# Transformer layer with causal grouped-query attention and top-2 mixture of experts

A Trainium2 kernel in raw Bass, and a series of changes to it. Each change is traced through the code, then its result is given.

`build` records operations on five lanes, one per engine queue; each operation returns a token of semaphore and count, and `issue` turns the tokens into waits. The generator chains in `order` interleave layer norm, projection with rotary embedding, scores, attention, routing and part of the shared expert, choosing the next piece by estimated times. The five PSUM banks in `ring` are handed out by `take`, with `free[bank]` holding the last readers' tokens, and `PT` is a ring of three slots guarded by `pt_free`. Late in attention and after it, expert weights are loaded over the `inner` buffers, and then 47 expert tiles are gathered, multiplied and scattered with adds into `out`. A last accumulating DMA adds the second-choice half of `out` onto the first half.

## The inputs

The reference program's inputs, by name, type and shape:

~~~text
L0_attn_x: float32 [4, 512, 256]
L0_attn_Wq: float32 [256, 256]
L0_attn_Wk: float32 [64, 256]
L0_attn_Wv: float32 [64, 256]
L0_attn_Wp: float32 [256, 256]
L0_ffn_gate_w: float32 [16, 256]
L0_ffn_w_gate_up: float32 [16, 256, 352]
L0_ffn_w_down: float32 [16, 176, 256]
L0_ffn_shared_gate_up: float32 [256, 704]
L0_ffn_shared_down: float32 [352, 256]
~~~

## The kernel

This version passes the check below.

~~~python
from contextlib import ExitStack
import numpy as np
import concourse.bass as bass
from concourse import mybir
F32 = mybir.dt.float32
F32R = mybir.dt.float32r
BF16 = mybir.dt.bfloat16
I32 = mybir.dt.int32
U32 = mybir.dt.uint32
ALU = mybir.AluOpType
ACT = mybir.ActivationFunctionType
AX = mybir.AxisListType.X
P = 128
NB, T, D = 4, 512, 256
NT = NB * T // P
NE, NI, NS = 16, 176, 352
HI = NI // 2
NTILE = 2 * NB * T // P + NE - 1
CW = 256 + 64 + 64 + NE
NEG = -3.0e38
YR = 4
EPS = 1e-5
SH = (128, 128, 96)
WHEN = {}
LAT = 230
def ready(*after):
    t = 0
    for tok in after:
        if isinstance(tok, list):
            t = max(t, ready(*tok))
        else:
            t = max(t, WHEN[tok[0].name, tok[1]])
    return t
class Lane:
    def __init__(self, sem):
        self.sem, self.n, self.ops, self.t = sem, 0, [], 0
    def do(self, fn, *after, ns=100):
        self.n += 1
        self.ops.append((after, fn, self.sem, 1))
        self.t = max(self.t, ready(*after)) + ns
        WHEN[self.sem.name, self.n] = self.t + LAT
        return (self.sem, self.n)
    def dma(self, fn, count, *after, ns=60, lat=2300):
        count.n += 16
        self.ops.append((after, fn, count.sem, 16))
        self.t = max(self.t, ready(*after)) + ns
        WHEN[count.sem.name, count.n] = self.t + lat
        return (count.sem, count.n)
    def wait(self, *after):
        self.ops.append((after, None, None, 0))
    def issue(self, eng):
        reached = {}
        for after, fn, sem, inc in self.ops:
            for tok in after:
                for s, v in tok if isinstance(tok, list) else [tok]:
                    if reached.get(s.name, 0) < v:
                        eng.wait_ge(s, v)
                        reached[s.name] = v
            if fn is not None:
                fn(eng).then_inc(sem, inc)
class Count:
    def __init__(self, sem):
        self.sem, self.n = sem, 0
def build(nc, a):
    WHEN.clear()
    with ExitStack() as ctx:
        def sb(name, shape, dt, where=ctx):
            return where.enter_context(nc.sbuf_tensor("t_" + name, shape, dt))
        def sem(name):
            return ctx.enter_context(nc.semaphore("s_" + name))
        def counts(name, n):
            return [Count(sem(f"{name}{i}")) for i in range(n)]
        pe, dve, act, pool, sp = (Lane(sem(n)) for n in ("pe", "dve", "act", "pool", "sp"))
        xn_d = nc.dram_tensor("xn_d", (NB * T, D), F32).ap()
        ps = ctx.enter_context(nc.psum_tensor("ps", [P, 8, 512], F32))
        free = [[] for _ in range(8)]
        wcat = sb("wcat", [P, 2, CW], F32)
        wp = sb("wp", [P, 2, D], F32)
        wsg = sb("wsg", [P, 2, 2 * NS], F32)
        wsd = sb("wsd", [P, 3, D], F32)
        idf = sb("idf", [P, P], F32)
        idb = sb("idb", [P, P], BF16)
        idr = sb("idr", [P, P], F32R)
        cmask = sb("cmask", [P, P], BF16)
        tri = sb("tri", [P, P], BF16)
        oneb = sb("oneb", [P, P], BF16)
        cosv = sb("cosv", [P, 4, 16], F32)
        sinv = sb("sinv", [P, 4, 16], F32)
        iota = sb("iota", [P, P], F32)
        iof = sb("iof", [P, 64], F32)
        tri16 = sb("tri16", [P, NE, NE], F32)
        posc = sb("posc", [P, NTILE], F32)
        tokc = sb("tokc", [P, 2 * NT], F32)
        xnT = sb("xnT", [P, 2, NB * T], F32)
        vaug = sb("vaug", [P, NT, 4, 32], F32)
        att = sb("att", [P, NT, D], F32)
        stt = sb("stt", [P, NT, 6], F32)
        mv = sb("mv", [P, NT, 2], F32)
        ve = sb("ve", [P, NT], F32)
        sd = sb("sd", [P, NT], F32)
        r0 = sb("r0", [P, NT], F32)
        r1 = sb("r1", [P, NT], F32)
        rs = sb("rs", [P, NT], F32)
        lg = sb("lg", [P, NT, NE], F32)
        m8 = sb("m8", [P, NT, 8], F32)
        i8 = sb("i8", [P, NT, 8], U32)
        ef = sb("ef", [P, 2, NT], F32)
        zz = sb("zz", [P, NT], F32)
        rz = sb("rz", [P, NT], F32)
        e2 = sb("e2", [P, NT], F32)
        ne = sb("ne", [P, NE], F32)
        nt = sb("nt", [P, NE], F32)
        off = sb("off", [P, NE], F32)
        cend = sb("cend", [P, NE], F32)
        phf = sb("phf", [P, 2 * NT], F32)
        plf = sb("plf", [P, 2 * NT], F32)
        tokv = sb("tokv", [P, 2 * NT], F32)
        wv = sb("wv", [P, 2, NT], F32)
        gw = sb("gw", [P, 2 * NTILE], F32)
        gidx = sb("gidx", [P, NTILE], U32)
        sidx = sb("sidx", [P, NTILE], U32)
        es = sb("es", [1, NTILE], F32)
        eo = sb("eo", [1, 2, NTILE], I32)
        oT = sb("oT", [P, 2, 512], F32)
        rd = sb("rd", [P, 2, 4, 4], F32)
        mhl = sb("mhl", [P, 2, 4, 8], F32R)
        nm = sb("nm", [P, 2, 4, 4], F32)
        mT = sb("mT", [8, 2, 512], F32)
        rope = ExitStack()
        t1 = sb("t1", [P, 2, 20, 16], F32, rope)
        t2 = sb("t2", [P, 2, 20, 16], F32, rope)
        rq = sb("rq", [P, 2, 20, 16], F32, rope)
        rope.close()
        A1 = sb("A1", [P, 2, NT, NE], F32)
        Ab = sb("Ab", [P, NT, NE], BF16)
        lz = sb("lz", [P, NT, NE], F32)
        pe_ = sb("pe_", [P, NT, NE], F32)
        pq = sb("pq", [P, 2, NT, NE], F32)
        gt = sb("gt", [P, NE, NE], F32)
        early = ExitStack()
        ec = sb("ec", [1, NTILE, NE], F32, early)
        early.close()
        ohp = sb("ohp", [P, 4, P], F32)
        oht = sb("oht", [P, 4, 2 * NTILE], F32)
        ph = sb("ph", [P, 2 * NT], U32)
        pl = sb("pl", [P, 2 * NT], U32)
        posu = sb("posu", [P, 2 * NT], U32)
        posf = sb("posf", [P, 2, NT], F32)
        sg = sb("sg", [P, 2, NS], F32)
        hh = sb("hh", [P, 2, NS], F32)
        hT = sb("hT", [P, 2, 3, P], F32)
        xr = sb("xr", [P, 2, D], F32)
        aT = sb("aT", [P, 2, 2, P], F32)
        fo = sb("fo", [P, 2, D], F32)
        inner = ExitStack()
        qst = sb("qst", [P, 8, 16, 64], F32R, inner)
        kst = sb("kst", [P, 8, 4, 64], F32R, inner)
        xb = sb("xb", [P, 2, 4, D], F32, inner)
        xn = sb("xn", [P, 4, D], F32, inner)
        sq = sb("sq", [P, 3, P], F32, inner)
        QS = sb("QS", [P, 3, 4, 512], F32R, inner)
        KS = sb("KS", [P, 3, 512], F32R, inner)
        PT = sb("PT", [P, 3, 4, 512], F32, inner)
        inner.close()
        wgu = sb("wgu", [P, NE, 2, 2 * NI], F32)
        wdn = sb("wdn", [HI, NE, 2, D], F32)
        XG = 4
        xg = sb("xg", [P, XG, D], F32)
        xgT = sb("xgT", [P, 2, 2, P], F32)
        yo = sb("yo", [P, YR, D], F32)
        c_x = counts("x", 4)
        c_t = Count(sem("t"))
        c_w = Count(sem("w"))
        c_k = Count(sem("k"))
        c_l = Count(sem("l"))
        c_z = Count(sem("z"))
        c_s = Count(sem("s"))
        x_v = a["x"].rearrange("(b i p) d -> b p i d", i=4, p=P)
        ld_x = [None] * 4
        def load_x(b, *after):
            ld_x[b] = sp.dma(lambda e: e.dma_start(xb[:, b % 2, :, :], x_v[b]), c_x[b], *after)
        load_x(0)
        w_ok = sp.dma(lambda e: e.dma_start(wcat[:], a["wcat"].rearrange("(k p) n -> p k n", p=P)), c_w)
        id_ok = sp.dma(lambda e: e.dma_start(idf[:], a["idf"]), c_l)
        for t, n in ((cosv, "cosv"), (sinv, "sinv"), (sq, "sq"), (iof, "iof"), (tri16, "tri16"), (posc, "posc"), (tokc, "tokc")):
            k_ok = sp.dma(lambda e, t=t, n=n: e.dma_start(t[:], a[n]), c_k)
        load_x(1)
        xt = PT[:, 2].rearrange("p h n -> p (h n)").rearrange("p (b i d) -> p b i d", b=2, d=D)
        for b in (2, 3):
            ld_t = sp.dma(lambda e, b=b: e.dma_start(xt[:, b - 2], x_v[b]), c_t)
        sp.dma(lambda e: e.dma_start(wp[:], a["wpT"].rearrange("(k p) n -> p k n", p=P)), c_s)
        sp.dma(lambda e: e.dma_start(wsg[:], a["wsg"].rearrange("(k p) n -> p k n", p=P)), c_s)
        sp.dma(lambda e: e.dma_start(wsd[:, 0:2, :], a["wsd"][0:256, :].rearrange("(k p) n -> p k n", p=P)), c_s)
        s_ok = sp.dma(lambda e: e.dma_start(wsd[0:96, 2, :], a["wsd"][256:NS, :]), c_s)
        dve.do(lambda e: e.tensor_copy(idb[:], idf[:]), id_ok)
        idr_ok = dve.do(lambda e: e.tensor_copy(idr[:], idf[:]), id_ok)
        v_one = pool.do(lambda e: e.memset(vaug[:, :, :, 16:32], 1.0))
        b_one = pool.do(lambda e: e.memset(oneb[:], 1.0))
        sq_ok = []
        ring = [0, 1, 4, 5, 7]
        def take(bank=None):
            return bank if bank is not None else min(ring, key=lambda k: ready(free[k]))
        def at(after, bank=None):
            return lambda: max(ready(*after), ready(free[bank]) if bank is not None else
                               min(ready(free[k]) for k in ring))
        def blocked(cond, then):
            return lambda: None if cond() else then()
        def order(chains, until):
            live = [[g, next(g, "end")] for g in chains]
            need = [c for c, u in zip(live, until) if u]
            while any(c[1] != "end" for c in need):
                best = None
                for c in live:
                    t = None if c[1] == "end" else c[1]()
                    if t is not None:
                        t = max(t, pe.t + 80)
                        if best is None or t < best[0]:
                            best = (t, c)
                best[1][1] = next(best[1][0], "end")
        c_xn = counts("xn", NB)
        xn_ok = [None] * NT
        xn_wr = [None] * NB
        xT_ok = [None] * NT
        xn_read = [None] * NB
        q_read = [None] * 16
        k_read = [None] * 16
        rot_free = [None, None]
        qk_ok = [None] * NT
        v_ok = [None] * NT
        lg_ok = [None] * NT
        rq_free = [[], []]
        n_ok = [None] * NB
        def x_in(b, j):
            return xb[:, b, j, :] if b < 2 else xt[:, b - 2, j, :]
        def stats(b):
            s = slice(4 * b, 4 * b + 4)
            for j in range(4):
                st = dve.do(lambda e, j=j: e.bn_stats(out=stt[:, 4 * b + j, :], in_=x_in(b, j)), ld_x[b] if b < 2 else ld_t)
            for j in range(4):
                ag = dve.do(lambda e, j=j: e.bn_aggr(out=mv[:, 4 * b + j, :], in_=stt[:, 4 * b + j, :]), st)
            v = dve.do(lambda e: e.tensor_scalar(ve[:, s], mv[:, s, 1], EPS, None, ALU.add), ag)
            q = act.do(lambda e: e.activation(sd[:, s], ve[:, s], ACT.Sqrt), v)
            c = dve.do(lambda e: e.reciprocal(r0[:, s], sd[:, s]), q)
            c = dve.do(lambda e: e.tensor_tensor(r1[:, s], r0[:, s], r0[:, s], ALU.mult), c)
            c = dve.do(lambda e: e.tensor_tensor(r1[:, s], r1[:, s], ve[:, s], ALU.mult), c)
            c = dve.do(lambda e: e.tensor_scalar(r1[:, s], r1[:, s], -0.5, 1.5, ALU.mult, ALU.add), c)
            n_ok[b] = dve.do(lambda e: e.tensor_tensor(rs[:, s], r1[:, s], r0[:, s], ALU.mult), c)
        def norm(b):
            prior = [xn_wr[b - 1], xn_read[b - 1]] if b >= 1 else []
            for j in range(4):
                i = 4 * b + j
                xn_ok[i] = dve.do(lambda e, j=j, i=i: e.tensor_scalar(
                    xn[:, j, :], xb[:, b % 2, j, :], mv[:, i, 0:1], rs[:, i:i + 1], ALU.subtract, ALU.mult),
                    n_ok[b], ld_x[b], *prior, ns=323)
            xn_wr[b] = sp.dma(lambda e: e.dma_start(
                xn_d.rearrange("(b i p) d -> b p i d", i=4, p=P)[b], xn[:]), c_xn[b], xn_ok[4 * b + 3])
        def turn(pair, bank):
            b, j = pair // 2, 2 * (pair % 2)
            for n in range(4):
                last = pe.do(lambda e, n=n: e.transpose(
                    ps[:, bank, n * P:(n + 1) * P],
                    xn[:, j + n % 2, (n // 2) * P:(n // 2 + 1) * P], idf[:]),
                    id_ok, xn_ok[2 * pair + 1], free[bank], ns=107)
            xn_read[b] = last
            c0 = 2 * pair * P
            ok = act.do(lambda e: e.copy(xnT[:, :, c0:c0 + 2 * P],
                                         ps[:, bank, :].rearrange("p (k t) -> p k t", k=2)), last, ns=478)
            free[bank] = [ok]
            xT_ok[2 * pair] = xT_ok[2 * pair + 1] = ok
        def project(i, bank):
            for k in range(2):
                mm = pe.do(lambda e, k=k: e.matmul(ps[:, bank, 0:CW], xnT[:, k, i * P:(i + 1) * P], wcat[:, k, :],
                                                   start=k == 0, stop=k == 1), w_ok, xT_ok[i], free[bank], ns=667)
            qk = ps[:, bank, 0:320].rearrange("p (h d) -> p h d", d=16)
            s, z = i % 2, i % 8
            cs = cosv[:, i % 4, :].unsqueeze(1).broadcast_to([P, 20, 16])
            dve.do(lambda e: e.tensor_tensor(t1[:, s], qk, cs, ALU.mult), mm, k_ok, ns=402)
            for o in range(2):
                sn = sinv[:, i % 4, 8 * o:8 * o + 8].unsqueeze(1).broadcast_to([P, 20, 8])
                d = dve.do(lambda e, o=o, sn=sn: e.tensor_tensor(
                    t2[:, s, :, 8 * o:8 * o + 8], qk[:, :, 8 - 8 * o:16 - 8 * o], sn, ALU.mult), mm, ns=235)
            v_ok[i] = act.do(lambda e: e.copy(
                vaug[:, i, :, 0:16], ps[:, bank, 320:384].rearrange("p (h d) -> p h d", d=16)), d)
            lg_ok[i] = act.do(lambda e: e.copy(lg[:, i, :], ps[:, bank, 384:CW]), d)
            free[bank] = [d, lg_ok[i]]
            old = [q_read[4 * (i // 4 - 2) + 3], k_read[4 * (i // 4 - 2) + 3]] if i >= 8 else []
            c = dve.do(lambda e: e.tensor_tensor(rq[:, s], t1[:, s], t2[:, s], ALU.add), d, rq_free[s], ns=402)
            qq = qst[:, z].rearrange("p h (r d) -> p h r d", d=16)
            q2 = rq[:, s, 0:16, :].unsqueeze(2).broadcast_to([P, 16, 2, 16])
            h1 = act.do(lambda e: e.copy(qq[:, :, 0:4:2, :], q2), c, *old, ns=520)
            kk = kst[:, z].rearrange("p h (r d) -> p h r d", d=16)
            h2 = act.do(lambda e: e.copy(
                kk[:, :, 0:4:3, :], rq[:, s, 16:20, :].unsqueeze(2).broadcast_to([P, 4, 2, 16])), c, *old, ns=200)
            pool.do(lambda e: e.tensor_tensor(qq[:, :, 1:4:2, :], q2, qq[:, :, 0:4:2, :].bitcast(F32),
                                              ALU.subtract), h1, ns=1225)
            qk_ok[i] = pool.do(lambda e: e.tensor_tensor(
                kk[:, :, 1:3, :], rq[:, s, 16:20, :].unsqueeze(2).broadcast_to([P, 4, 2, 16]),
                kk[:, :, 0:1, :].bitcast(F32).broadcast_to([P, 4, 2, 16]), ALU.subtract), h2, ns=417)
            rq_free[s] = [qk_ok[i]]
        def batch(b, banks):
            if b >= 1:
                yield blocked(lambda: xn_read[b - 1] is None or n_ok[b] is None, lambda: dve.t)
                norm(b)
            for p in range(2):
                bank = banks[p] if banks else None
                yield at([xn_ok[4 * b + 2 * p + 1]], bank)
                turn(2 * b + p, take(bank))
            for j in range(4):
                bank = banks[2 + j] if banks else None
                if b >= 2:
                    yield blocked(lambda: k_read[4 * (b - 2) + 3] is None, lambda: 0)
                yield at([xT_ok[4 * b + j]], bank)
                project(4 * b + j, take(bank))
        c_m = counts("m", 3)
        c_mt = [None] * 16
        st_read = [None] * 16
        pt_free = [[], [], []]
        npt = [0]
        o_ok = [None] * 16
        att_ok = [None] * 16
        mT_free = [[], []]
        dups, nm_ok = {}, {}
        def turn_qk(u):
            b, g, r = u // 4, u % 4, u % 3
            yield blocked(lambda: qk_ok[4 * b + 3] is None or (u >= 3 and st_read[u - 3] is None), lambda: 0)
            prior = [st_read[u - 3]] if u >= 3 else []
            got = []
            for hp in range(2):
                yield at([qk_ok[4 * b + 3]])
                bk = take()
                for tb in range(4):
                    z = (4 * b + tb) % 8
                    h = 4 * g + 2 * hp
                    src = qst[:, z, h:h + 2, :].rearrange("p h r -> p (h r)")
                    last = pe.do(lambda e, src=src, tb=tb, bk=bk: e.transpose(
                        ps[:, bk, tb * P:(tb + 1) * P].bitcast(F32R), src, idr[:]),
                        qk_ok[4 * b + tb], idr_ok, free[bk], ns=55)
                if hp == 1:
                    q_read[u] = last
                c1 = act.do(lambda e, hp=hp, bk=bk: e.copy(QS[0:64, r, 2 * hp, :], ps[0:64, bk, :]),
                            last, *prior, ns=478)
                c2 = dve.do(lambda e, hp=hp, bk=bk: e.tensor_copy(QS[0:64, r, 2 * hp + 1, :], ps[64:128, bk, :]),
                            last, *prior, ns=598)
                free[bk] = [c1, c2]
                got += [c1, c2]
            yield at([qk_ok[4 * b + 3]])
            bk = take()
            for tb in range(4):
                z = (4 * b + tb) % 8
                last = pe.do(lambda e, tb=tb, z=z, bk=bk: e.transpose(
                    ps[0:64, bk, tb * P:(tb + 1) * P].bitcast(F32R), kst[:, z, g, :], idr[:]), free[bk], ns=55)
            k_read[u] = last
            c1 = act.do(lambda e, bk=bk: e.copy(KS[0:64, r, :], ps[0:64, bk, :]), last, *prior, ns=478)
            free[bk] = [c1]
            dups[u] = got + [c1]
        def scores(u):
            r, w = u % 3, u % 2
            yield blocked(lambda: u not in dups or (u >= 2 and c_mt[u - 2] is None), lambda: 0)
            for tb in range(4):
                n = (tb + 1) * P
                per = 4 // (tb + 1) if tb < 2 else 1
                for h0 in range(0, 4, per):
                    yield at(dups[u])
                    bank = take()
                    view = ps[:, bank, 0:per * n].rearrange("p (j n) -> p j n", n=n)
                    mk = cmask[:].unsqueeze(1).broadcast_to([P, per, P])
                    pe.do(lambda e, view=view, mk=mk, n=n: e.matmul(
                        view[:, :, n - P:n], idb[:], mk, start=True, stop=True, skip_group_check=True),
                        sq_ok, free[bank], ns=max(per * 55, 107))
                    for j in range(per):
                        mm = pe.do(lambda e, j=j, h0=h0, tb=tb, n=n, bank=bank: e.matmul(
                            ps[:, bank, j * n:(j + 1) * n], QS[0:64, r, h0 + j, tb * P:(tb + 1) * P], KS[0:64, r, 0:n],
                            start=False, stop=True, skip_group_check=True), dups[u], ns=max(n / 2.4, 107))
                    d = dve.do(lambda e, view=view, tb=tb, h0=h0, per=per: e.tensor_reduce(
                        out=nm[:, w, tb, h0:h0 + per], in_=view, axis=AX, op=ALU.max, negate=True), mm,
                        ns=60 + per * n)
                    free[bank] = [d]
            mr = mhl[:, w]
            c = dve.do(lambda e: e.tensor_copy(mr[:, :, 0:4], nm[:, w]), d)
            c = dve.do(lambda e: e.tensor_tensor(mr[:, :, 4:8], nm[:, w], mr[:, :, 0:4].bitcast(F32), ALU.subtract), c)
            nm_ok[u] = c
        def shift(u):
            r, w = u % 3, u % 2
            yield blocked(lambda: u not in nm_ok, lambda: 0)
            c = nm_ok[u]
            yield at([c])
            bk = take()
            for tb in range(4):
                last = pe.do(lambda e, tb=tb, bk=bk: e.transpose(
                    ps[0:8, bk, tb * P:(tb + 1) * P].bitcast(F32R), mhl[:, w, tb, :], idr[:]), c, free[bk], ns=55)
            c = dve.do(lambda e, bk=bk: e.tensor_copy(mT[:, w, :], ps[0:8, bk, :]), last, mT_free[w], ns=598)
            free[bk] = [c]
            for half in range(2):
                c_mt[u] = sp.dma(lambda e, half=half: e.dma_start(
                    QS[64 + half:65 + half, r, :, :].bitcast(F32),
                    mT[4 * half:4 * half + 4, w, :]), c_m[r], c)
            mT_free[w] = [c_mt[u]]
        sel, chunk = {}, {}
        nw = [0]
        def attend(u):
            r = u % 3
            yield blocked(lambda: c_mt[u] is None, lambda: 0)
            for sb_ in range(4):
                n = 512 - sb_ * P
                chunk[u, sb_] = cs = npt[0] % 3
                yield blocked(lambda: nw[0] < npt[0] - 2, lambda: 0)
                npt[0] += 1
                nh = (1, 1, 2, 4)[sb_]
                for h0 in range(0, 4, nh):
                    yield at([c_mt[u]])
                    bk = take()
                    for j in range(nh):
                        mm = pe.do(lambda e, j=j, bk=bk, n=n, sb_=sb_, h0=h0: e.matmul(
                            ps[:, bk, j * n:(j + 1) * n], KS[0:66, r, sb_ * P:(sb_ + 1) * P],
                            QS[0:66, r, h0 + j, sb_ * P:512], start=True, stop=True),
                            free[bk], c_mt[u], k_one[r], ns=max(n / 2.4, 107))
                    ex = act.do(lambda e, bk=bk, cs=cs, h0=h0, nh=nh, n=n: e.activation(
                        PT[:, cs, h0:h0 + nh, 0:n], ps[:, bk, 0:nh * n].rearrange("p (h n) -> p h n", n=n),
                        ACT.Exp, scale=0.25), mm, pt_free[cs], ns=60 + nh * n * 0.83)
                    free[bk] = [ex]
                sel[u, sb_] = pool.do(lambda e, cs=cs: e.affine_select(
                    out=PT[:, cs, :, 0:P], in_=PT[:, cs, :, 0:P], pattern=[[0, 4], [1, P]],
                    compare_op=ALU.is_ge, fill=0.0, base=0, channel_multiplier=-1), ex, ns=594)
            st_read[u] = mm
        def weigh(u):
            b, g = u // 4, u % 4
            yield blocked(lambda: u >= 2 and att_ok[u - 2] is None, lambda: 0)
            for sb_ in range(4):
                yield blocked(lambda: (u, sb_) not in sel, lambda: 0)
                yield at([sel[u, sb_]], 6)
                n0 = sb_ * P
                cs = chunk[u, sb_]
                for h in range(4):
                    mm = pe.do(lambda e, h=h, n0=n0, cs=cs, sb_=sb_: e.matmul(
                        ps[32 * h:32 * h + 32, 6, n0:512], vaug[:, 4 * b + sb_, g, :], PT[:, cs, h, 0:512 - n0],
                        start=sb_ == 0, stop=sb_ == 3), sel[u, sb_], v_one, v_ok[4 * b + sb_], free[6],
                        ns=(512 - n0) * 5 / 3 / 4 + 20)
                pt_free[cs] = [mm]
                nw[0] += 1
            o_ok[u] = act.do(lambda e: e.copy(oT[:, u % 2, :], ps[:, 6, :]), mm, ns=478)
            free[6] = [o_ok[u]]
        def settle(u):
            b, g, w = u // 4, u % 4, u % 2
            yield blocked(lambda: o_ok[u] is None, lambda: 0)
            yield at([o_ok[u]])
            bk = take()
            for tb in range(4):
                last = pe.do(lambda e, tb=tb: e.transpose(
                    ps[:, bk, tb * P:(tb + 1) * P], oT[:, w, tb * P:(tb + 1) * P], idf[:]), o_ok[u], free[bk], ns=107)
            v = ps[:, bk, :].rearrange("p (t h d) -> p t h d", h=4, d=32)
            c = dve.do(lambda e: e.reciprocal(rd[:, w], v[:, :, :, 16]), last, ns=165)
            c = dve.do(lambda e: e.tensor_tensor(
                att[:, 4 * b:4 * b + 4, 64 * g:64 * g + 64].rearrange("p t (h d) -> p t h d", d=16),
                v[:, :, :, 0:16], rd[:, w].unsqueeze(3).broadcast_to([P, 4, 4, 16]), ALU.mult), c, ns=335)
            free[bk] = [c]
            att_ok[u] = c
        g_ok = []
        p_ok = []
        e_ok = []
        def route():
            yield blocked(lambda: qk_ok[NT - 1] is None, lambda: dve.t)
            dve.wait(qk_ok[NT - 1], qk_ok[NT - 2])
            for i in range(NT):
                c = dve.do(lambda e, i=i: e.max(out=m8[:, i, :], in_=lg[:, i, :]), lg_ok[i])
            for i in range(NT):
                c = dve.do(lambda e, i=i: e.max_index(out=i8[:, i, :], in_max=m8[:, i, :], in_values=lg[:, i, :]), c)
            yield lambda: dve.t - 1000
            c1 = dve.do(lambda e: e.tensor_copy(ef[:, 0, :], i8[:, :, 0]), c)
            c1 = dve.do(lambda e: e.tensor_copy(ef[:, 1, :], i8[:, :, 1]), c)
            io16 = iof[:, 0:NE].unsqueeze(1).broadcast_to([P, NT, NE])
            for s in range(2):
                c = dve.do(lambda e, s=s: e.tensor_tensor(
                    A1[:, s], io16, ef[:, s, :].unsqueeze(2).broadcast_to([P, NT, NE]), ALU.is_equal), c1, k_ok)
            ab = dve.do(lambda e: e.tensor_tensor(Ab[:], A1[:, 0], A1[:, 1], ALU.add), c)
            yield lambda: dve.t - 1000
            c = dve.do(lambda e: e.tensor_tensor(
                lz[:], lg[:], m8[:, :, 0:1].broadcast_to([P, NT, NE]), ALU.subtract), c1)
            c3 = dve.do(lambda e: e.tensor_tensor(e2[:], m8[:, :, 1], m8[:, :, 0], ALU.subtract), c)
            x1 = act.do(lambda e: e.activation(lz[:], lz[:], ACT.Exp), c3)
            x2 = act.do(lambda e: e.activation(e2[:], e2[:], ACT.Exp), c3)
            c = dve.do(lambda e: e.tensor_reduce(out=zz[:], in_=lz[:], axis=AX, op=ALU.add), x1)
            c = dve.do(lambda e: e.reciprocal(rz[:], zz[:]), c)
            dve.do(lambda e: e.tensor_copy(wv[:, 0, :], rz[:]), c)
            w_ok2 = dve.do(lambda e: e.tensor_tensor(wv[:, 1, :], e2[:], rz[:], ALU.mult), c, x2)
            yield at([ab])
            rb = take()
            cb = min((k for k in ring if k != rb), key=lambda k: ready(free[k]))
            pe.do(lambda e: e.matmul(ps[:, rb, 0:256], tri[:], Ab[:].rearrange("p i e -> p (i e)"),
                                     start=True, stop=True, skip_group_check=True), ab, sq_ok, free[rb])
            for i in range(NT - 1):
                n = NT - 1 - i
                rr = pe.do(lambda e, i=i, n=n: e.matmul(
                    ps[:, rb, 16 * (i + 1):256].rearrange("p (i e) -> p i e", e=NE), oneb[:],
                    Ab[:, i:i + 1, :].broadcast_to([P, n, NE]), start=False, stop=True,
                    skip_group_check=True), b_one)
            for i in range(NT):
                nn = pe.do(lambda e, i=i: e.matmul(ps[:, cb, 0:NE], oneb[:], Ab[:, i, :],
                                                   start=i == 0, stop=i == NT - 1), free[cb])
            c = dve.do(lambda e: e.tensor_copy(ne[:], ps[:, cb, 0:NE]), nn)
            free[cb] = [c]
            c = dve.do(lambda e: e.tensor_tensor(
                gt[:], ne[:].unsqueeze(2).broadcast_to([P, NE, NE]),
                iof[:, 48:64].unsqueeze(1).broadcast_to([P, NE, NE]), ALU.is_gt), c)
            c = dve.do(lambda e: e.tensor_reduce(out=nt[:], in_=gt[:], axis=AX, op=ALU.add), c)
            c = dve.do(lambda e: e.tensor_tensor(
                gt[:], tri16[:], nt[:].unsqueeze(1).broadcast_to([P, NE, NE]), ALU.mult), c)
            c = dve.do(lambda e: e.tensor_reduce(out=off[:], in_=gt[:], axis=AX, op=ALU.add), c)
            co = dve.do(lambda e: e.tensor_tensor(cend[:], off[:], nt[:], ALU.add), c)
            c = dve.do(lambda e: e.scalar_tensor_tensor(
                out=pe_[:], in0=off[:].unsqueeze(1).broadcast_to([P, NT, NE]), scalar=128.0,
                in1=ps[:, rb, 0:256].rearrange("p (i e) -> p i e", e=NE), op0=ALU.mult, op1=ALU.add), rr, c)
            free[rb] = [c]
            for s in range(2):
                c2 = dve.do(lambda e, s=s: e.tensor_tensor(pq[:, s], A1[:, s], pe_[:], ALU.mult), c)
            for s in range(2):
                c = dve.do(lambda e, s=s: e.tensor_reduce(out=posf[:, s, :], in_=pq[:, s], axis=AX, op=ALU.add), c2)
            c = dve.do(lambda e: e.tensor_copy(posu[:], posf[:].rearrange("p s i -> p (s i)")), c)
            c1 = dve.do(lambda e: e.tensor_scalar(ph[:], posu[:], 7, None, ALU.logical_shift_right), c)
            c1 = dve.do(lambda e: e.tensor_scalar(pl[:], posu[:], 127, None, ALU.bitwise_and), c)
            c = dve.do(lambda e: e.tensor_copy(phf[:], ph[:]), c1)
            c = dve.do(lambda e: e.tensor_copy(plf[:], pl[:]), c1)
            yield lambda: dve.t - 1000
            k = dve.do(lambda e: e.tensor_tensor(
                ec[:], cend[0:1, :].unsqueeze(1).broadcast_to([1, NTILE, NE]),
                iof[0:1, 0:NTILE].unsqueeze(2).broadcast_to([1, NTILE, NE]), ALU.is_le), co)
            k = dve.do(lambda e: e.tensor_reduce(out=es[:], in_=ec[:], axis=AX, op=ALU.add), k)
            k = dve.do(lambda e: e.tensor_scalar(es[:], es[:], float(NE - 1), None, ALU.min), k)
            dve.do(lambda e: e.tensor_scalar(eo[:, 0, :], es[:], float(4 * NI), None, ALU.mult), k)
            e_ok.append(dve.do(lambda e: e.tensor_scalar(eo[:, 1, :], es[:], float(2 * D), None, ALU.mult), k))
            yield lambda: dve.t - 1000
            c4 = dve.do(lambda e: e.tensor_scalar(ph[:], posu[:], YR * P - 1, None, ALU.bitwise_and), c)
            c = dve.do(lambda e: e.tensor_copy(tokv[:], ph[:]), c4)
            c = dve.do(lambda e: e.tensor_tensor(tokv[:], tokc[:], tokv[:], ALU.subtract), c)
            used = [[], [], [], []]
            wf = wv[:].rearrange("p s i -> p (s i)")
            for n0 in range(0, 2 * NT, 2):
                yield lambda: dve.t - 1000
                d = []
                for n in (n0, n0 + 1):
                    w = n % 4
                    dve.do(lambda e, n=n, w=w: e.tensor_scalar(
                        ohp[:, w, :], iota[:], plf[:, n:n + 1], None, ALU.is_equal), c, sq_ok, used[w])
                    dve.do(lambda e, n=n, w=w: e.tensor_scalar(
                        oht[:, w, 0:NTILE], iota[:, 0:NTILE], phf[:, n:n + 1], tokv[:, n:n + 1],
                        ALU.is_equal, ALU.mult))
                    d.append(dve.do(lambda e, n=n, w=w: e.tensor_scalar(
                        oht[:, w, NTILE:], iota[:, 0:NTILE], phf[:, n:n + 1], wf[:, n:n + 1],
                        ALU.is_equal, ALU.mult), w_ok2))
                yield at(d)
                bank = take()
                for n in (n0, n0 + 1):
                    w = n % 4
                    mm = pe.do(lambda e, n=n, w=w, bank=bank: e.matmul(
                        ps[:, bank, 0:2 * NTILE], ohp[:, w, :], oht[:, w, :], start=n % 2 == 0, stop=n % 2 == 1,
                        skip_group_check=True), d[n % 2], free[bank], ns=157)
                    used[w] = [mm]
                if n0 == 0:
                    g1 = dve.do(lambda e, bank=bank: e.tensor_copy(gw[:], ps[:, bank, 0:2 * NTILE]), mm)
                else:
                    g1 = dve.do(lambda e, bank=bank: e.tensor_tensor(
                        gw[:], ps[:, bank, 0:2 * NTILE], gw[:], ALU.add), mm, g1)
                free[bank] = [g1]
            gf = gw[:, 0:NTILE]
            c = dve.do(lambda e: e.tensor_tensor(gf, gf, posc[:], ALU.add), g1)
            p_ok.append(dve.do(lambda e: e.tensor_copy(sidx[:], gf), c))
            g_ok.append(dve.do(lambda e: e.tensor_scalar(gidx[:], sidx[:], NB * T - 1, None, ALU.bitwise_and), p_ok[-1]))
        c_xr = counts("xr", 2)
        c_o = counts("o", 2)
        xr_free = [[], []]
        hh_free = [[], []]
        hT_free = [[], []]
        aT_free = [[], []]
        o_wr = [None] * NT
        def shared(i, ga, gb, hb, ab, smooth):
            w = i % 2
            yield blocked(lambda: att_ok[4 * (i // 4) + 3] is None, lambda: 0)
            ld = sp.dma(lambda e: e.dma_start(xr[:, w, :], a["x"][i * P:(i + 1) * P, :]), c_xr[w], xr_free[w])
            for half, bank in ((0, ga), (1, gb)):
                for k in range(2):
                    yield at([s_ok], bank)
                    mm = pe.do(lambda e, k=k, half=half, bank=bank: e.matmul(
                        ps[:, bank, 0:NS], xnT[:, k, i * P:(i + 1) * P], wsg[:, k, half * NS:(half + 1) * NS],
                        start=k == 0, stop=k == 1), s_ok, free[bank], ns=587)
                    if k == 1:
                        free[bank] = [mm]
            if smooth:
                si = act.do(lambda e: e.activation(sg[:, w, :], ps[:, ga, 0:NS], ACT.Tanh, scale=0.5),
                            mm, hh_free[w], ns=344)
                m1 = dve.do(lambda e: e.scalar_tensor_tensor(
                    out=sg[:, w, :], in0=sg[:, w, :], scalar=1.0, in1=ps[:, ga, 0:NS], op0=ALU.add, op1=ALU.mult),
                    si, ns=435)
                mu = dve.do(lambda e: e.scalar_tensor_tensor(
                    out=hh[:, w, :], in0=ps[:, gb, 0:NS], scalar=0.5, in1=sg[:, w, :],
                    op0=ALU.mult, op1=ALU.mult), m1, hh_free[w], ns=435)
            else:
                m1 = si = act.do(lambda e: e.activation(sg[:, w, :], ps[:, ga, 0:NS], ACT.Silu), mm, hh_free[w], ns=344)
                mu = dve.do(lambda e: e.tensor_tensor(hh[:, w, :], sg[:, w, :], ps[:, gb, 0:NS], ALU.mult),
                            si, hh_free[w], ns=435)
            free[ga], free[gb] = [m1], [mu]
            yield at([mu], hb)
            for k, n in enumerate(SH):
                last = pe.do(lambda e, k=k, n=n: e.transpose(
                    ps[0:n, hb, k * P:(k + 1) * P], hh[:, w, 128 * k:128 * k + n], idf[:]), mu, free[hb], ns=107)
            hh_free[w] = [last]
            c1 = act.do(lambda e: e.copy(hT[:, w, 0:2, :], ps[:, hb, 0:256].rearrange("p (k t) -> p k t", t=P)),
                        last, hT_free[w], ns=264)
            c1 = act.do(lambda e: e.copy(hT[0:96, w, 2, :], ps[0:96, hb, 256:384]), last, ns=158)
            free[hb] = [c1]
            yield at([att_ok[4 * (i // 4) + 3]], ab)
            for k in range(2):
                last = pe.do(lambda e, k=k: e.transpose(
                    ps[:, ab, k * P:(k + 1) * P], att[:, i, k * P:(k + 1) * P], idf[:]),
                    att_ok[4 * (i // 4) + 3], free[ab], ns=107)
            c2 = dve.do(lambda e: e.tensor_copy(aT[:, w], ps[:, ab, 0:256].rearrange("p (k t) -> p k t", t=P)),
                        last, aT_free[w], ns=331)
            for k, n in enumerate(SH):
                yield at([c1, c2], ab)
                pe.do(lambda e, k=k, n=n: e.matmul(
                    ps[:, ab, 256:512], hT[0:n, w, k, :], wsd[0:n, k, :], start=k == 0, stop=False), c1, c2, ns=427)
            for k in range(2):
                mm = pe.do(lambda e, k=k: e.matmul(ps[:, ab, 256:512], aT[:, w, k, :], wp[:, k, :],
                                                   start=False, stop=k == 1), ns=427)
            hT_free[w] = aT_free[w] = [mm]
            prior = [o_wr[i - 2]] if i >= 2 else [z_wr]
            c = dve.do(lambda e: e.tensor_tensor(fo[:, w, :], ps[:, ab, 256:512], xr[:, w, :], ALU.add),
                       mm, ld, *prior, ns=335)
            free[ab] = [c]
            xr_free[w] = [c]
            o_wr[i] = sp.dma(lambda e: e.dma_start(a["out"][i * P:(i + 1) * P, :], fo[:, w, :]), c_o[w], c)
        c_g = counts("g", XG)
        c_y = counts("y", YR)
        c_we = Count(sem("we"))
        xg_free = [[] for _ in range(XG)]
        gat = [None] * NTILE
        moe = [dict() for _ in range(NTILE)]
        y_wr = [None] * NTILE
        w_exp = []
        def load_up(*after):
            for e_ in range(NE):
                sp.dma(lambda e, e_=e_: e.dma_start(
                    wgu[:, e_], a["wgu"][e_].rearrange("(k p) n -> p k n", p=P)), c_we, *after)
        def load_down(*after):
            for e_ in range(NE):
                t = sp.dma(lambda e, e_=e_: e.dma_start(
                    wdn[:, e_], a["wdn"][e_].rearrange("(k p) n -> p k n", p=HI)), c_we, *after)
            w_exp.append(t)
        def gather(n):
            s = n % XG
            gat[n] = pool.dma(lambda e, n=n: e.indirect_dma_start(
                out=xg[:, s, :], out_offset=None, in_=xn_d,
                in_offset=bass.IndirectOffsetOnAxis(ap=gidx[:, n:n + 1], axis=0)), c_g[s], g_ok, xn_wr, xg_free[s])
        def moe_in(n):
            w, bank = n % 2, 2 + n % 2
            for k in range(2):
                last = pe.do(lambda e, k=k: e.transpose(
                    ps[:, bank, k * P:(k + 1) * P], xg[:, n % XG, k * P:(k + 1) * P], idf[:]), gat[n], free[bank])
            xg_free[n % XG] = [last]
            c = act.do(lambda e: e.copy(xgT[:, w], ps[:, bank, 0:256].rearrange("p (k t) -> p k t", t=P)), last)
            free[bank] = [c]
            moe[n]["x"] = c
        up_at = {}
        def up_load(e, n):
            return e.value_load(eo[0:1, 0, n:n + 1], min_val=0, max_val=(NE - 1) * 4 * NI)
        def moe_up(n):
            w, bank = n % 2, n % 2
            cell = {}
            def first(e):
                cell["v"] = up_at.pop(n) if n else up_load(e, n)
                return mul(e, 0)
            def mul(e, k):
                r = wgu[:].rearrange("p e k n -> p (e k n)")[:, bass.ds(cell["v"] + k * 2 * NI, 2 * NI)]
                return e.matmul(ps[:, bank, 0:2 * NI], xgT[:, w, k, :], r, start=k == 0, stop=k == 1)
            pe.do(first, e_ok, w_exp, moe[n]["x"], free[bank])
            def second(e):
                if n + 1 < NTILE:
                    up_at[n + 1] = up_load(e, n + 1)
                return mul(e, 1)
            mm = pe.do(second)
            si = act.do(lambda e: e.activation(sg[:, w, 0:NI], ps[:, bank, 0:NI], ACT.Silu), mm)
            mu = dve.do(lambda e: e.tensor_tensor(hh[:, w, 0:NI], sg[:, w, 0:NI], ps[:, bank, NI:2 * NI], ALU.mult), si)
            free[bank] = [mu]
            moe[n]["h"] = mu
        def moe_turn(n):
            w, bank = n % 2, 4 + n % 2
            for k in range(2):
                last = pe.do(lambda e, k=k: e.transpose(
                    ps[0:HI, bank, k * P:(k + 1) * P], hh[:, w, HI * k:HI * k + HI], idf[:]), moe[n]["h"], free[bank])
            c = dve.do(lambda e: e.tensor_copy(
                hT[0:HI, w, 0:2, :], ps[0:HI, bank, 0:256].rearrange("p (k t) -> p k t", t=P)), last)
            free[bank] = [c]
            moe[n]["t"] = c
        down_at = {}
        def down_load(e, n):
            return e.value_load(eo[0:1, 1, n:n + 1], min_val=0, max_val=(NE - 1) * 2 * D)
        def moe_down(n):
            w, bank, s = n % 2, 6 + n % 2, n % YR
            cell = {}
            def first(e):
                cell["v"] = down_at.pop(n) if n else down_load(e, n)
                return mul(e, 0)
            def second(e):
                if n + 1 < NTILE:
                    down_at[n + 1] = down_load(e, n + 1)
                return mul(e, 1)
            def mul(e, k):
                r = wdn[:].rearrange("p e k n -> p (e k n)")[:, bass.ds(cell["v"] + k * D, D)]
                return e.matmul(ps[:, bank, 0:D], hT[0:HI, w, k, :], r, start=k == 0, stop=k == 1)
            pe.do(first, moe[n]["t"], free[bank])
            mm = pe.do(second)
            prior = [y_wr[n - YR]] if n >= YR else []
            c = dve.do(lambda e: e.tensor_scalar(
                yo[:, s, :], ps[:, bank, 0:D], gw[:, NTILE + n:NTILE + n + 1], None, ALU.mult), mm, *prior)
            free[bank] = [c]
            moe[n]["y"] = c
        def scatter(n):
            s = n % YR
            before = [] if n else [z_wr, o_wr[NT - 1], o_wr[NT - 2]]
            y_wr[n] = pool.dma(lambda e: e.indirect_dma_start(
                out=a["out"], out_offset=bass.IndirectOffsetOnAxis(ap=sidx[:, n:n + 1], axis=0),
                in_=yo[:, s, :], in_offset=None, compute_op=ALU.add), c_y[s], p_ok, moe[n]["y"], before)
        def chain(*gens):
            for g in gens:
                yield from g
        zero_ok = pool.do(lambda e: e.memset(fo[:, 0, :], 0.0))
        z_wr = sp.dma(lambda e: e.dma_start(
            a["out"][NB * T:, :].rearrange("(i p) d -> p i d", p=P),
            fo[:, 0:1, :].broadcast_to([P, NT + YR, D])), c_z, zero_ok)
        def front():
            yield from batch(0, [7, 6, 4, 5, 0, 1])
            yield from batch(1, None)
            load_x(3, xn_ok[7])
            yield from batch(2, None)
            yield from batch(3, None)
        def shifts():
            for u in range(16):
                yield from shift(u)
            yield lambda: ready(c_mt[15])
            sp.wait(q_read[15], k_read[15], xn_ok[15], c_mt[15])
            load_up()
        EARLY = 11
        stats(0)
        norm(0)
        k_one = [dve.do(lambda e, s=s: e.memset(KS[64:66, s, :].bitcast(F32), 1.0), ns=550) for s in range(3)]
        for n, t in enumerate((cmask, tri, iota)):
            sq_ok[:] = [dve.do(lambda e, n=n, t=t: e.tensor_copy(t[:], sq[:, n, :]), k_ok)]
        load_x(2, xn_ok[3])
        for b in (1, 2, 3):
            stats(b)
        pt_free[2] = [n_ok[3]]
        order([chain(*[attend(u) for u in range(16)]), chain(*[weigh(u) for u in range(16)]),
               chain(*[settle(u) for u in range(16)]), shifts(), route(),
               chain(*[scores(u) for u in range(16)]), chain(*[turn_qk(u) for u in range(16)]), front(),
               chain(*[shared(i, 2, 3, 2, 3, True) for i in range(EARLY)])], [1] * 9)
        over = [st_read[15], q_read[15], k_read[15], *pt_free[0], *pt_free[1], *pt_free[2], xn_wr[3]]
        for lane in (sp, pool, act, dve):
            lane.wait(over)
        load_down()
        for n in range(XG):
            gather(n)
        late = [shared(i, 2 * (i % 2), 2 * (i % 2) + 1, 4 + i % 2, 6 + i % 2, False) for i in range(EARLY, NT)]
        order([chain(*late[0::2]), chain(*late[1::2])], [1, 1])
        moe_in(0)
        moe_in(1)
        for n in range(NTILE + 1):
            if n >= 1:
                moe_turn(n - 1)
            if n < NTILE:
                moe_up(n)
            if n >= 1:
                moe_down(n - 1)
                scatter(n - 1)
            if n + 2 < NTILE:
                moe_in(n + 2)
                if n + XG < NTILE:
                    gather(n + XG)
        c_f = Count(sem("f"))
        done = pool.dma(lambda e: e.dma_start(
            a["out"][0:NB * T, :].rearrange("(p i) d -> p i d", p=P),
            a["out"][NB * T:2 * NB * T, :].rearrange("(p i) d -> p i d", p=P), accum_op=ALU.add,
            max_dma_last_dim=8192), c_f, y_wr[-YR:])
        sp.wait(done)
        block = ctx.enter_context(nc.Block())
        block.sync(lambda e: sp.issue(e))
        block.gpsimd(lambda e: pool.issue(e))
        block.scalar(lambda e: act.issue(e))
        block.vector(lambda e: dve.issue(e))
        block.tensor(lambda e: pe.issue(e))
def constants():
    half = 8
    inv = (np.float32(1.0) / np.float32(10000.0) ** (np.arange(half, dtype=np.float32) / np.float32(half)))
    ang = np.arange(T, dtype=np.float32)[:, None] * inv.astype(np.float32)[None, :]
    cos, sin = np.cos(ang).astype(np.float32), np.sin(ang).astype(np.float32)
    cosv = np.concatenate([cos, cos], 1).reshape(4, P, 16).transpose(1, 0, 2)
    sinv = np.concatenate([-sin, sin], 1).reshape(4, P, 16).transpose(1, 0, 2)
    r = np.arange(P)
    iof = np.concatenate([np.arange(48), np.arange(16) * 128]).astype(np.float32)
    e = np.arange(NE)
    return {
        "idf": np.eye(P, dtype=np.float32),
        "sq": np.stack([np.where(r[None, :] > r[:, None], NEG, 0.0), r[:, None] < r[None, :],
                        np.broadcast_to(r, (P, P))], axis=1).astype(np.float32),
        "iof": np.broadcast_to(iof, (P, 64)).astype(np.float32),
        "tri16": np.broadcast_to((e[None, :] < e[:, None]), (P, NE, NE)).astype(np.float32),
        "posc": (r[:, None] + np.arange(NTILE) % YR * P + 2 * NB * T).astype(np.float32),
        "tokc": (r[:, None] + np.arange(2 * NT) * P - 2 * NB * T).astype(np.float32),
        "cosv": cosv,
        "sinv": sinv,
    }
def kernel(L0_attn_x, L0_attn_Wq, L0_attn_Wk, L0_attn_Wv, L0_attn_Wp, L0_ffn_gate_w, L0_ffn_w_gate_up,
           L0_ffn_w_down, L0_ffn_shared_gate_up, L0_ffn_shared_down):
    import concourse.bacc as bacc
    from concourse.bass_utils import run_bass_kernel_spmd
    f = np.asarray
    arrays = {
        "x": f(L0_attn_x).reshape(NB * T, D),
        "wcat": np.concatenate([f(L0_attn_Wq).T, f(L0_attn_Wk).T, f(L0_attn_Wv).T, f(L0_ffn_gate_w).T], axis=1),
        "wpT": f(L0_attn_Wp).T,
        "wgu": f(L0_ffn_w_gate_up),
        "wdn": f(L0_ffn_w_down),
        "wsg": f(L0_ffn_shared_gate_up),
        "wsd": f(L0_ffn_shared_down),
        **constants(),
    }
    nc = bacc.Bacc("TRN2", target_bir_lowering=False, num_devices=1)
    ins, aps = {}, {}
    for n, v in arrays.items():
        v = np.ascontiguousarray(v)
        ins["in_" + n] = v
        aps[n] = nc.dram_tensor("in_" + n, v.shape, mybir.dt.from_np(v.dtype), kind="ExternalInput").ap()
    aps["out"] = nc.dram_tensor("out_0", (2 * NB * T + YR * P, D), F32, kind="ExternalOutput").ap()
    build(nc, aps)
    r = run_bass_kernel_spmd(nc, [ins], core_ids=[0])
    return r.results[0]["out_0"][:NB * T].reshape(NB, T, D)
~~~

## The check

Each version is built for the chip and then run in the instruction-level simulator with its race detector on. The run must end, and the outputs must be finite and agree with the reference within bounds. A version can fail by a data race (a PSUM bank conflict among them), a semaphore race, a deadlock, NaN or inf, wrong values, a read of memory that it has not written, or a refusal by the build. The simulator fills memory that was never written with NaN and refuses most reads of bytes that still belong to an earlier tile.

## Change 1, to the kernel above

~~~diff
--- before.py
+++ after.py
@@ -366,11 +366,11 @@
                     mk = cmask[:].unsqueeze(1).broadcast_to([P, per, P])
                     pe.do(lambda e, view=view, mk=mk, n=n: e.matmul(
                         view[:, :, n - P:n], idb[:], mk, start=True, stop=True, skip_group_check=True),
-                        sq_ok, free[bank], ns=max(per * 55, 107))
+                        sq_ok, free[bank], ns=per * 55)
                     for j in range(per):
                         mm = pe.do(lambda e, j=j, h0=h0, tb=tb, n=n, bank=bank: e.matmul(
                             ps[:, bank, j * n:(j + 1) * n], QS[0:64, r, h0 + j, tb * P:(tb + 1) * P], KS[0:64, r, 0:n],
-                            start=False, stop=True, skip_group_check=True), dups[u], ns=max(n / 2.4, 107))
+                            start=False, stop=True, skip_group_check=True), dups[u], ns=n / 2.4)
                     d = dve.do(lambda e, view=view, tb=tb, h0=h0, per=per: e.tensor_reduce(
                         out=nm[:, w, tb, h0:h0 + per], in_=view, axis=AX, op=ALU.max, negate=True), mm,
                         ns=60 + per * n)
@@ -413,7 +413,7 @@
                         mm = pe.do(lambda e, j=j, bk=bk, n=n, sb_=sb_, h0=h0: e.matmul(
                             ps[:, bk, j * n:(j + 1) * n], KS[0:66, r, sb_ * P:(sb_ + 1) * P],
                             QS[0:66, r, h0 + j, sb_ * P:512], start=True, stop=True),
-                            free[bk], c_mt[u], k_one[r], ns=max(n / 2.4, 107))
+                            free[bk], c_mt[u], k_one[r], ns=n / 2.4)
                     ex = act.do(lambda e, bk=bk, cs=cs, h0=h0, nh=nh, n=n: e.activation(
                         PT[:, cs, h0:h0 + nh, 0:n], ps[:, bk, 0:nh * n].rearrange("p (h n) -> p h n", n=n),
                         ACT.Exp, scale=0.25), mm, pt_free[cs], ns=60 + nh * n * 0.83)
@@ -464,7 +464,7 @@
                 c = dve.do(lambda e, i=i: e.max(out=m8[:, i, :], in_=lg[:, i, :]), lg_ok[i])
             for i in range(NT):
                 c = dve.do(lambda e, i=i: e.max_index(out=i8[:, i, :], in_max=m8[:, i, :], in_values=lg[:, i, :]), c)
-            yield lambda: dve.t - 1000
+            yield lambda: dve.t
             c1 = dve.do(lambda e: e.tensor_copy(ef[:, 0, :], i8[:, :, 0]), c)
             c1 = dve.do(lambda e: e.tensor_copy(ef[:, 1, :], i8[:, :, 1]), c)
             io16 = iof[:, 0:NE].unsqueeze(1).broadcast_to([P, NT, NE])
~~~

The change alters time estimates in `scores` and `attend` and one resume time in `route`, which `order` and `take` use to choose emission order and PSUM banks. Two things are to be checked: whether each reuse of a `ring` bank or `PT` slot is guarded by tokens in whatever order results, and whether the `route` steps after the altered yield wait on tokens for all they read.

The `ns` values and yielded times feed `Lane.t`, `WHEN`, `order` and `take`; `issue` builds its waits from tokens alone. Each chain that uses `ring` calls `take()` after a yield and does not yield again until `free[...]` is rebound to the readers' tokens: `[d]` in `scores`, `[ex]` in `attend`, `[c]` for `rb` and `cb` in `route`. The first matmul into a bank waits on `free[bank]`, whichever bank is picked. For `PT`, chunk c passes `nw[0] < npt[0] - 2` only when chunks 0 to c−3 are weighed, so `pt_free[cs]` holds the matmul of chunk c−3 in the same one of three slots. Chunk 2 finds `n_ok[3]`, which follows the last read of `xt`.

After the altered yield, both `ef` copies wait on `c`, the sixteenth `max_index`. The `A1` compares wait on `c1` and `k_ok`, `lz` waits on `c1`, and each `lg` row was awaited through `lg_ok[i]`. Both `Exp` operations wait on `c3`. Every token belongs to an operation recorded earlier, so the waits form no circle.

Verdict: it passes the check.

Result: the version passed the check.

## Change 2, to the kernel above

~~~diff
--- before.py
+++ after.py
@@ -714,7 +714,7 @@
             moe[n]["y"] = c
         def scatter(n):
             s = n % YR
-            before = [] if n else [z_wr, o_wr[NT - 1], o_wr[NT - 2]]
+            before = [y_wr[n - 1]] if n else [z_wr, o_wr[NT - 1], o_wr[NT - 2]]
             y_wr[n] = pool.dma(lambda e: e.indirect_dma_start(
                 out=a["out"], out_offset=bass.IndirectOffsetOnAxis(ap=sidx[:, n:n + 1], axis=0),
                 in_=yo[:, s, :], in_offset=None, compute_op=ALU.add), c_y[s], p_ok, moe[n]["y"], before)
@@ -722,20 +722,22 @@
             for g in gens:
                 yield from g
         zero_ok = pool.do(lambda e: e.memset(fo[:, 0, :], 0.0))
-        z_wr = sp.dma(lambda e: e.dma_start(
-            a["out"][NB * T:, :].rearrange("(i p) d -> p i d", p=P),
-            fo[:, 0:1, :].broadcast_to([P, NT + YR, D])), c_z, zero_ok)
+        z_wr = sp.dma(lambda e: e.dma_start(a["out"][NB * T:NB * T + P, :], fo[:, 0, :]), c_z, zero_ok)
         def front():
             yield from batch(0, [7, 6, 4, 5, 0, 1])
             yield from batch(1, None)
             load_x(3, xn_ok[7])
+            yield lambda: dve.t
+            stats(2)
+            yield lambda: dve.t
+            stats(3)
             yield from batch(2, None)
             yield from batch(3, None)
         def shifts():
             for u in range(16):
                 yield from shift(u)
             yield lambda: ready(c_mt[15])
-            sp.wait(q_read[15], k_read[15], xn_ok[15], c_mt[15])
+            act.wait(q_read[15], k_read[15], xn_ok[15], c_mt[15])
             load_up()
         EARLY = 11
         stats(0)
~~~

The change serializes the scatters, shrinks the `z_wr` store to 128 rows, adds `stats(2)` and `stats(3)` calls in `front`, and moves the wait before `load_up` from `sp` to `act`. Two things are to be checked: whether every `out` row that `scatter` adds into has been written beforehand, and whether the added `stats` calls read `PT[:, 2]` while it still holds `x`, ordered against `attend`.

`out` has 4608 rows. `scatter` adds first choices into rows 0–2047, which `o_wr` stores, second choices into 2048–4095, and empty slots into 4096–4607. The new `z_wr` stores `a["out"][NB * T:NB * T + P, :]`, rows 2048–2175, so rows 2176–4607 are unwritten when the adds read them. That is a fault, but the scatters are recorded after all attention work.

`pt_free[2] = [n_ok[3]]` runs before `order` and holds the token of the first `stats(3)`. The added calls rebind `n_ok` and leave that list alone; their `bn_stats` read `xt`, which is `PT[:, 2]`, and wait only on `ld_t`. The first refills of slot 2 are chunks 2, 5 and 8, the last of these being `attend(2)` at `sb_` 0, and by then `pt_free[2]` is the `weigh` matmul of chunk 5. The `Exp` of chunk 8 waits on that and on `mm`; neither carries a token of the added `bn_stats`, so these are uncovered wherever `order` records them behind the DVE work that the two tokens and ACT's earlier waits reach back to. ACT then writes `PT[:, 2, 0, 0:512]` with no wait on the DVE read of its first 256 columns: a data race, met before any scatter.

Verdict: it fails with a data race.

Result: the version failed with a data race.

~~~text
RaceCondition: Single-core race (core 0)
WRITE(t_PT) without proper synchronization with prior op READ(t_PT) which is DVE instruction #165, but this WRITE is only synchronized with DVE instructions through #160.
Prior Instruction I-2003 : DVE BNStats out=[dt.float32@t_stt_set+48:[[96, 128], [1, 6]]] in=[dt.float32@t_PT_set+4096:[[6144, 128], [1, 256]]]  update:S[s_dve]++1
Current Instruction I-979 : ACT Activation wait:S[s_pe]>=263 out=[dt.float32@t_PT_set+4096:[[6144, 128], [1, 512]]] in=[dt.float32@ps_set:[[4096, 128], [1, 512]], 0, 0.25, 0] func=ActivationFunctionType.Exp  update:S[s_act]++1
  Fil
~~~

## Change 3, to the kernel above

~~~diff
--- before.py
+++ after.py
@@ -169,7 +169,6 @@
         xgT = sb("xgT", [P, 2, 2, P], F32)
         yo = sb("yo", [P, YR, D], F32)
         c_x = counts("x", 4)
-        c_t = Count(sem("t"))
         c_w = Count(sem("w"))
         c_k = Count(sem("k"))
         c_l = Count(sem("l"))
@@ -182,21 +181,20 @@
         load_x(0)
         w_ok = sp.dma(lambda e: e.dma_start(wcat[:], a["wcat"].rearrange("(k p) n -> p k n", p=P)), c_w)
         id_ok = sp.dma(lambda e: e.dma_start(idf[:], a["idf"]), c_l)
+        load_x(1)
         for t, n in ((cosv, "cosv"), (sinv, "sinv"), (sq, "sq"), (iof, "iof"), (tri16, "tri16"), (posc, "posc"), (tokc, "tokc")):
             k_ok = sp.dma(lambda e, t=t, n=n: e.dma_start(t[:], a[n]), c_k)
-        load_x(1)
-        xt = PT[:, 2].rearrange("p h n -> p (h n)").rearrange("p (b i d) -> p b i d", b=2, d=D)
-        for b in (2, 3):
-            ld_t = sp.dma(lambda e, b=b: e.dma_start(xt[:, b - 2], x_v[b]), c_t)
         sp.dma(lambda e: e.dma_start(wp[:], a["wpT"].rearrange("(k p) n -> p k n", p=P)), c_s)
         sp.dma(lambda e: e.dma_start(wsg[:], a["wsg"].rearrange("(k p) n -> p k n", p=P)), c_s)
         sp.dma(lambda e: e.dma_start(wsd[:, 0:2, :], a["wsd"][0:256, :].rearrange("(k p) n -> p k n", p=P)), c_s)
         s_ok = sp.dma(lambda e: e.dma_start(wsd[0:96, 2, :], a["wsd"][256:NS, :]), c_s)
         dve.do(lambda e: e.tensor_copy(idb[:], idf[:]), id_ok)
         idr_ok = dve.do(lambda e: e.tensor_copy(idr[:], idf[:]), id_ok)
+        for n, t in enumerate((cmask, tri, iota)):
+            sq_ok = dve.do(lambda e, n=n, t=t: e.tensor_copy(t[:], sq[:, n, :]), k_ok)
         v_one = pool.do(lambda e: e.memset(vaug[:, :, :, 16:32], 1.0))
         b_one = pool.do(lambda e: e.memset(oneb[:], 1.0))
-        sq_ok = []
+        k_one = [dve.do(lambda e, s=s: e.memset(KS[64:66, s, :].bitcast(F32), 1.0)) for s in range(3)]
         ring = [0, 1, 4, 5, 7]
         def take(bank=None):
             return bank if bank is not None else min(ring, key=lambda k: ready(free[k]))
@@ -230,12 +228,10 @@
         lg_ok = [None] * NT
         rq_free = [[], []]
         n_ok = [None] * NB
-        def x_in(b, j):
-            return xb[:, b, j, :] if b < 2 else xt[:, b - 2, j, :]
         def stats(b):
             s = slice(4 * b, 4 * b + 4)
             for j in range(4):
-                st = dve.do(lambda e, j=j: e.bn_stats(out=stt[:, 4 * b + j, :], in_=x_in(b, j)), ld_x[b] if b < 2 else ld_t)
+                st = dve.do(lambda e, j=j: e.bn_stats(out=stt[:, 4 * b + j, :], in_=xb[:, b % 2, j, :]), ld_x[b])
             for j in range(4):
                 ag = dve.do(lambda e, j=j: e.bn_aggr(out=mv[:, 4 * b + j, :], in_=stt[:, 4 * b + j, :]), st)
             v = dve.do(lambda e: e.tensor_scalar(ve[:, s], mv[:, s, 1], EPS, None, ALU.add), ag)
@@ -251,7 +247,7 @@
                 i = 4 * b + j
                 xn_ok[i] = dve.do(lambda e, j=j, i=i: e.tensor_scalar(
                     xn[:, j, :], xb[:, b % 2, j, :], mv[:, i, 0:1], rs[:, i:i + 1], ALU.subtract, ALU.mult),
-                    n_ok[b], ld_x[b], *prior, ns=323)
+                    n_ok[b], *prior, ns=323)
             xn_wr[b] = sp.dma(lambda e: e.dma_start(
                 xn_d.rearrange("(b i p) d -> b p i d", i=4, p=P)[b], xn[:]), c_xn[b], xn_ok[4 * b + 3])
         def turn(pair, bank):
@@ -729,6 +725,10 @@
             yield from batch(0, [7, 6, 4, 5, 0, 1])
             yield from batch(1, None)
             load_x(3, xn_ok[7])
+            yield lambda: dve.t
+            stats(2)
+            yield lambda: dve.t
+            stats(3)
             yield from batch(2, None)
             yield from batch(3, None)
         def shifts():
@@ -740,13 +740,8 @@
         EARLY = 11
         stats(0)
         norm(0)
-        k_one = [dve.do(lambda e, s=s: e.memset(KS[64:66, s, :].bitcast(F32), 1.0), ns=550) for s in range(3)]
-        for n, t in enumerate((cmask, tri, iota)):
-            sq_ok[:] = [dve.do(lambda e, n=n, t=t: e.tensor_copy(t[:], sq[:, n, :]), k_ok)]
         load_x(2, xn_ok[3])
-        for b in (1, 2, 3):
-            stats(b)
-        pt_free[2] = [n_ok[3]]
+        stats(1)
         order([chain(*[attend(u) for u in range(16)]), chain(*[weigh(u) for u in range(16)]),
                chain(*[settle(u) for u in range(16)]), shifts(), route(),
                chain(*[scores(u) for u in range(16)]), chain(*[turn_qk(u) for u in range(16)]), front(),
~~~

The change drops the `x` copy staged in `PT[:, 2]`, computes `stats(2)` and `stats(3)` from `xb` inside `front`, and moves the `KS` memsets and `sq` copies earlier. Two things are to be checked: whether `load_x(2)` and `load_x(3)` overwrite an `xb` half only after its last reader, and whether `n_ok[b]` alone orders `norm(b)` after the load of its batch.

`xb` has two halves, picked by `b % 2`. Half 0 is read for batch 0 by the four `bn_stats` of `stats(0)` and the four `tensor_scalar` of `norm(0)`, all on `dve`; `load_x(2, xn_ok[3])` waits on the last of these. Each operation adds one to the lane's semaphore and the queue is in order, so that count covers all eight reads. Half 1 is the same: `load_x(3, xn_ok[7])` stands after `batch(1, None)`, which has recorded `norm(1)`, and waits on its fourth operation.

`norm(b)` waits on `n_ok[b]`, the end of the chain `bn_stats`, `bn_aggr`, the `EPS` add, `Sqrt`, `reciprocal` and four more steps. Every `bn_stats` waits on `ld_x[b]`, the full 16 of a semaphore that `c_x` gives to this batch alone. So `n_ok[b]` implies that the load has landed. `stats(2)` and `stats(3)` follow `load_x(2, ...)` and `load_x(3, ...)` and precede `batch(2, None)`, so each token exists when it is used.

Nothing is staged in `PT[:, 2]` now, so its empty `pt_free[2]` omits no reader. `sq_ok` is the third copy's token and covers all three.

Verdict: it passes the check.

Result: the version passed the check.

## Change 4, on top of change 3

~~~diff
--- before.py
+++ after.py
@@ -710,7 +710,7 @@
             moe[n]["y"] = c
         def scatter(n):
             s = n % YR
-            before = [] if n else [z_wr, o_wr[NT - 1], o_wr[NT - 2]]
+            before = [y_wr[n - 1]] if n else [z_wr, o_wr[NT - 1], o_wr[NT - 2]]
             y_wr[n] = pool.dma(lambda e: e.indirect_dma_start(
                 out=a["out"], out_offset=bass.IndirectOffsetOnAxis(ap=sidx[:, n:n + 1], axis=0),
                 in_=yo[:, s, :], in_offset=None, compute_op=ALU.add), c_y[s], p_ok, moe[n]["y"], before)
@@ -718,9 +718,7 @@
             for g in gens:
                 yield from g
         zero_ok = pool.do(lambda e: e.memset(fo[:, 0, :], 0.0))
-        z_wr = sp.dma(lambda e: e.dma_start(
-            a["out"][NB * T:, :].rearrange("(i p) d -> p i d", p=P),
-            fo[:, 0:1, :].broadcast_to([P, NT + YR, D])), c_z, zero_ok)
+        z_wr = sp.dma(lambda e: e.dma_start(a["out"][NB * T:NB * T + P, :], fo[:, 0, :]), c_z, zero_ok)
         def front():
             yield from batch(0, [7, 6, 4, 5, 0, 1])
             yield from batch(1, None)
@@ -735,7 +733,7 @@
             for u in range(16):
                 yield from shift(u)
             yield lambda: ready(c_mt[15])
-            sp.wait(q_read[15], k_read[15], xn_ok[15], c_mt[15])
+            act.wait(q_read[15], k_read[15], xn_ok[15], c_mt[15])
             load_up()
         EARLY = 11
         stats(0)
~~~

The change makes each scatter wait for the one before, reduces the `z_wr` store to 128 rows of `out`, and moves the wait before `load_up` from `sp` to `act`. Two things are to be checked: whether every `out` row that `scatter` accumulates into has been written beforehand, and whether the `sp` loads of `wgu` remain ordered after all accesses to the `qst`, `kst` and `xb` bytes they overwrite.

`out` has 2 · 2048 + 512 = 4608 rows. Through `tokc` and `posc`, `sidx` sends a first choice to its token's row, a second choice to 2048 plus that row, and an empty slot to 4096–4607. `o_wr` stores rows 0–2047, and the new `z_wr` stores only rows 2048–2175. Waiting on `y_wr[n - 1]` orders the adds but writes nothing, so `compute_op=ALU.add` reads NaN in rows 2176–4607.

`wgu` takes 16 · 2 · 352 · 4 = 45056 bytes per partition: `qst` (32768), `kst` (8192) and the 4096 bytes of `xb[:, 0]`. On `sp` its loads follow the DMAs of `shift(15)`, which wait for the DVE copy into `mT`. That copy waits for PE transposes queued behind `scores(15)` and every `turn_qk` transpose. Batch 3's `turn_qk` waits on `qk_ok[12]` to `qk_ok[15]`, which lie behind `norm(3)` and so behind `norm(2)`. This place holds without the `sp` wait.

The final DMA adds rows 2048–4095 onto rows 0–2047. Rows 128–2047 of the returned output, 1920 of 2048, receive NaN.

Verdict: it produces NaN or inf.

Result: the version produced NaN or inf.

~~~text
NonfiniteError: out_0 has 491520 nan elements, 93.75%
~~~
